# Gated attention layer and ternary-weight feed-forward block with layer norms

A Trainium2 kernel in raw Bass, and a series of changes to it. Each change is traced through the code, then its result is given.

The kernel runs five engine programs in one block, and semaphore counts alone order them. Attention covers 16 batches of 8 head pairs, 128 pair steps, and `LAG`, `FRONT`, `AHEAD`, `FIRST`, `TAIL` and `TAIL_LAST` set the steps at which stages of a pair or batch are issued; the weights of the feed-forward part are meanwhile made ternary in six chunks, one per 16 steps, passing through `F_BANK`. The feed-forward part then handles one batch as a unit: at unit step k it runs `stats` for unit k, `up` for k-2, `sum`, `down` and `z` for k-3, and `out` for k-4. PE writes the PSUM banks, ACT applies Silu, squares and the norms, DVE multiplies, subtracts and takes statistics, and Pool makes the low halves of the hidden tiles, the inverse deviations and, for all units but the last, the residual sum. Unit buffers come in pairs indexed by the parity of the unit, and SP stores `res[0]` and `res[1]` as `res_done` and `tile_done` rise.

## The inputs

The reference program's inputs, by name, type and shape:

~~~text
L0_attn_x: float32 [16, 256, 256]
L0_attn_Wq: float32 [2048, 256]
L0_attn_Wkv: float32 [256, 256]
L0_attn_Wkvh: float32 [32, 256]
L0_attn_Wg: float32 [32, 256]
L0_attn_Wout: float32 [256, 2048]
L0_ffn_w_gate_up: float32 [2048, 256]
L0_ffn_w_proj: float32 [256, 1024]
~~~

## The kernel

This version passes the check below. Parts that the changes do not touch are left out, as marked.

~~~python
from contextlib import ExitStack
import numpy as np
import concourse.bass as bass
from concourse import mybir
F32 = mybir.dt.float32
F32R = mybir.dt.float32r
BF16 = mybir.dt.bfloat16
ACT = mybir.ActivationFunctionType
ALU = mybir.AluOpType
AX = mybir.AxisListType
P = 128
BATCH, N, E = 16, 256, 256
H, D = 16, 128
FF = 4 * E
GROUP = 64
LN_EPS = 1e-5
RMS_EPS = float(np.finfo(np.float32).eps)
ROPE_BASE = 10000.0
NT = N // P
ET = E // P
TILES = BATCH * NT
HP = 2
PAIRS = H // HP
STEPS = BATCH * PAIRS
FT = FF // P
MASKED = -1e30
ARENA = 15360
LAG = dict(project=0, cos=0, swap=0, key=0, rope=1, score=1, softmax=2, turn=3, value=4, out=5)
DRAIN = LAG["out"] + 3
VH_STEP = 1
FRONT = dict(turn=0, split=0, split_lo=1, keys=1, gates=2, gates_one=2, key_swap=2, key_cos=3, key_sin=3, key_rope=4,
             decay_a=3, decay_b=4, coef=5, weigh=5, sum=6, store=6, values=5, values_hi=6, values_lo=6, vh=7)
AHEAD = dict(stats_a=3, stats_b=4, invert=5, bias=6, norm_a=6, norm_b=7)
FIRST = dict(stats_a=0, stats_b=0, invert=0, bias=1, norm_a=1, norm_b=1, turn=2, split=2, split_lo=3, keys=3, gates=4,
             gates_one=4, key_swap=4, key_cos=5, key_sin=5, key_rope=6, decay_a=5, decay_b=5, coef=5, weigh=5, sum_late=5,
             store=6, values=5, values_hi=6, values_lo=6, vh=7)
TAIL = dict(copy=5, stats=7, invert=7, bias=8, norm_a=11, norm_b=12, add=14)
TAIL_LAST = dict(copy=5, stats=6, invert=6, bias=7, norm_a=7, norm_b=7, add=7)
FLAG = dict(stats=0, norm=1, turn=1, up=2, sum=3, down=3, z=3, out=4)
FDRAIN = FLAG["out"]
FLEAD = 8
FSTART = PAIRS + 1
FC = 2
WSTEP = dict(cast=1, sum=2, scale=3, above=8, below=10, decide=15, sign=16, change=16, finish=17, turn=23, copy=23,
             store_chunk=23, next_load=13)
CHUNKS = 6
ROUND = 2 * PAIRS
ROWS_STEP = 1
KH_LEAD = 2
PLACE_DVE = {PAIRS - 6: 0, PAIRS - 4: 1, PAIRS - 2: 2, PAIRS: 3}
PLACE_POOL = {PAIRS: 4, PAIRS + 1: 5}
def sandwich_kernel(nc, x, wq, wkv, wkvh, wg, wout, wgu, wproj, rope, out):
    ctx = ExitStack()
    with ctx:
        def sb(name, shape, dt=F32):
            return ctx.enter_context(nc.sbuf_tensor(name, shape, dt))
        def sem(name):
            return ctx.enter_context(nc.semaphore(name))
        X = sb("X", [P, TILES, E])
# ... lines 60 to 106 left out
        T = [carve(HP, 3 * P) for _ in range(2)]
# ... lines 108 to 129 left out
        QF = 4
# ... lines 131 to 179 left out
        rows_dram = nc.dram_tensor("w_rows", [CHUNKS + 1, P, FF], F32, kind="Internal").ap()
        tern_dram = nc.dram_tensor("w_tern_t", [CHUNKS, P, FF // 2], F32, kind="Internal").ap()
        kh_dram = nc.dram_tensor("kh_rows", [BATCH, H, N], F32, kind="Internal").ap()
        psum = ctx.enter_context(nc.psum_tensor("psum", [P, 8, 512], F32))
        bank = [psum[:, i, :] for i in range(8)]
        Q_BANK, O_BANK, Y_BANK, F_BANK = bank[0], bank[5], bank[6], bank[7]
        S_BANK, PT_BANK = bank[1:3], bank[3:5]
        Z_BANK = [bank[4], bank[6]]
# ... lines 188 to 220 left out
        x2_stats, x2_aggr, x2_eps, x2_neg, x2_inv, x2_biased, x2_norm, x2_turned, x2_hi_done, x2_lo_done = (
            sem(f"x2_{k}") for k in ("stats", "aggr", "eps", "neg", "inv", "biased", "norm", "turned", "hi_done",
                                     "lo_done"))
        gate_ready, up_ready, gate_silu, h_ready, h_squared, ht_hi_done, ht_lo_done = (
            sem(k) for k in ("gate_ready", "up_ready", "gate_silu", "h_ready", "h_squared", "ht_hi_done", "ht_lo_done"))
        h_added, h_summed, sum_ready, z_floored, z_ready = (
            sem(k) for k in ("h_added", "h_summed", "sum_ready", "z_floored", "z_ready"))
        z_stats, z_aggr, z_eps, z_neg, z_inv, z_biased, z_norm, res_done = (
            sem(k) for k in ("z_stats", "z_aggr", "z_eps", "z_neg", "z_inv", "z_biased", "z_norm", "res_done"))
        tile_done = sem("tile_done")
        stored = [sem(f"stored{i}") for i in range(2)]
        block = ctx.enter_context(nc.Block())
        def at_least(eng, s, value):
            if not (isinstance(value, int) and value <= 0):
                eng.wait_ge(s, value)
        def pair_at(g0, s, lag):
            g = g0 + (s - lag)
            if isinstance(g0, int) and not 0 <= g < STEPS:
                return None
            return g, (s - lag) % PAIRS, s < lag
        def front_at(g0, s, stage):
            if g0 == 0 and FIRST.get(stage) == s:
                return PAIRS
            if g0 + 2 * PAIRS < STEPS and AHEAD.get(stage) == s:
                return g0 + 2 * PAIRS
            if 0 < g0 and g0 + PAIRS < STEPS and FRONT.get(stage) == s:
                return g0 + PAIRS
# ... lines 248 to 251 left out
            if TAIL[stage] % PAIRS == s and g0 >= (back + 1) * PAIRS and (g0 < STEPS or back):
                return g0 - (back + 1) * PAIRS
        def head_count(g, j):
            return g * HP + (j + 1)
        def chunk_at(g0, s, stage):
            at = g0 + s - PAIRS - WSTEP[stage]
            if at % ROUND == 0 and 0 <= at < CHUNKS * ROUND:
                return PAIRS + at
        def chunks_turned(c0):
            return min(CHUNKS, max(0, (c0 - PAIRS - ROUND) // ROUND))
        def chunks_done(c0, of=1):
            return (c0 + PAIRS) * of
        def over_batches(eng, batch):
            for g0 in range(0, STEPS, PAIRS):
                batch(g0, g0 // PAIRS % 2, PAIRS)
            batch(STEPS, 0, DRAIN)
        def unit_at(u0, s, lag):
            u = u0 + (s - lag)
            if isinstance(u0, int) and not 0 <= u < BATCH:
                return None
            return u, (s - lag) % 2
        def last_unit(u):
            return isinstance(u, int) and u == BATCH - 1
        def early_unit_step(g0, s, step):
            if isinstance(g0, int) and g0 + s >= STEPS - PAIRS + FSTART:
                step(0, g0 + s - (STEPS - PAIRS + FSTART))
        def over_units(eng, step):
            for s in range(PAIRS + DRAIN - FSTART, FLEAD):
                step(0, s)
            for u in range(FLEAD, BATCH, 2):
                for s in range(2):
                    step(u, s)
            for s in range(FDRAIN):
                step(BATCH, s)
        def place_at(g0, s, where):
            if isinstance(g0, int) and g0 + s >= STEPS - PAIRS:
                return where.get(g0 + s - (STEPS - PAIRS))
        def x_tiles(g0):
            return x_batch(g0, NT * E // PAIRS)
        def x_batch(u, size=NT * E):
            flat = X[:, :, :].rearrange("p t e -> p (t e)")
            return flat[:, bass.ds(u * size, NT * E)].rearrange("p (t e) -> p t e", e=E)
        turn_banks = (0, 1, 3, 4, 5, 6, 2, 3, 4, 5, 6, 3, 4, 5, 6, 5, 6, 6)
        LATER, LATER_STEPS = 2 + QF // 2, (4, 9, 13, 15, 17, 18)
# ... lines 296 to 310 left out
        def is_first(g0, s):
            return isinstance(g0, int) and g0 + s == 0
        def later_turns(g0, s):
            if isinstance(g0, int) and g0 == 0 and s + 1 < len(LATER_STEPS):
                return range(LATER_STEPS[s], LATER_STEPS[s + 1])
            return ()
        @block.sync
        def _(sp):
# ... lines 319 to 352 left out
            def batch(g0, par, steps):
                for s in range(steps):
                    if isinstance(g0, int) and g0 == STEPS - PAIRS and s == 0:
                        sp.wait_ge(wt_in, 16 + 16 * CHUNKS)
                        sp.wait_ge(wt_stored, 16 + 16 * CHUNKS)
                        for c in range(CHUNKS):
                            sp.dma_start(w_final[c], tern_dram[c]).then_inc(wt_back, 16)
                    c0 = front_at(g0, s, "store")
                    if c0 is not None:
                        store_kh(c0, 1 - par)
                    spread_kh(g0, s + KH_LEAD)
                    if isinstance(g0, int) and g0 == 0 and s >= ROWS_STEP and s < ROWS_STEP + CHUNKS:
                        c = min(1 + s - ROWS_STEP, CHUNKS - 1)
                        o, i_ = rows_dram[1 + s - ROWS_STEP], pr_rows[c - (CHUNKS - ET)] if c >= CHUNKS - ET else gu_rows[c]
                        if c < CHUNKS - ET:
                            o = o.rearrange("p (t e) -> p t e", e=E)
                        sp.dma_start(o, i_).then_inc(wt_rows, 16)
                    if isinstance(g0, int) and g0 == 0 and s == PAIRS - 1:
                        sp.wait_ge(w_turned, len(turns))
                        sp.dma_start(w_stage.rearrange("p (t e) -> p t e", e=E), gu_rows[0]).then_inc(wt_in, 16)
                        sp.dma_start(X[:, half:TILES, :], tile_rows[:, half:TILES, :]).then_inc(x_rest, 16)
                    c0 = chunk_at(g0, s, "next_load")
                    if c0 is not None:
                        rows = rows_flat[bass.ds(address(c0 * (P * FF // ROUND) + P * FF // 2), P * FF)]
                        sp.wait_ge(wt_rows, 16 * CHUNKS)
                        sp.dma_start(w_stage, rows.rearrange("(p f) -> p f", f=FF)).then_inc(wt_in, 16)
                    c0 = chunk_at(g0, s, "store_chunk")
                    if c0 is not None:
                        rows = tern_flat[bass.ds(address(c0 * (P * FF // 2 // ROUND) - P * FF // 4), P * FF // 2)]
                        sp.wait_ge(wt_copied, chunks_done(c0) + ROUND)
                        sp.dma_start(rows.rearrange("(p f) -> p f", f=FF // 2), w_turned_bf).then_inc(wt_stored, 16)
            store_kh(0, 0)
# ... lines 385 to 388 left out
            out_rows = out.rearrange("b (t p) e -> p (b t) e", p=P)
            with sp.Fori(0, BATCH - 3, 2) as u:
                for i in range(2):
                    rows = out_rows[:, bass.ds(address((u + i) * NT), NT), :]
                    sp.wait_ge(res_done, u + i + 1)
                    sp.dma_start(rows, res[i]).then_inc(stored[i], 16)
            sp.wait_ge(res_done, BATCH - 1)
            sp.dma_start(out_rows[:, TILES - 2 * NT:TILES - NT, :], res[0]).then_inc(stored[0], 16)
            for t in range(NT):
                sp.wait_ge(*((tile_done, t + 1) if t < NT - 1 else (res_done, BATCH)))
                sp.dma_start(out_rows[:, TILES - NT + t, :], res[1][:, t, :]).then_inc(stored[1], 16)
            sp.wait_ge(stored[0], 16 * BATCH // 2)
            sp.wait_ge(stored[1], 16 * BATCH // 2 + 16)
        @block.gpsimd
        def _(pool):
            nc.gpsimd.memset(minus_half[:, :], -0.5).then_inc(zeroed, 1)
            nc.gpsimd.memset(ident[:, :], 0.0).then_inc(zeroed, 1)
            nc.gpsimd.memset(ident_bf[:, :], 0.0).then_inc(zeroed, 1)
            nc.gpsimd.memset(eps[:, :], LN_EPS).then_inc(zeroed, 1)
# ... lines 408 to 426 left out
            def key_rope(c0, par):
                pool.wait_ge(k_sin_done, c0 + PAIRS)
                pool.wait_ge(k_cos_done, c0 + PAIRS)
                at_least(pool, k_scaled, c0 - PAIRS)
                nc.gpsimd.tensor_tensor(keys[par], k_cos, k_swap, ALU.add).then_inc(k_ready, PAIRS)
            def invert_y(c0):
                pool.wait_ge(ln2_aggr, c0 + PAIRS)
# ... lines 434 to 474 left out
            def split_hidden(u, i, c):
                tiles = slice(c * FC, (c + 1) * FC)
                pool.wait_ge(ht_hi_done, u * (FT // FC) + (c + 1))
                nc.gpsimd.tensor_tensor(ht_lo[i][:, tiles, :], hid[i][:, tiles, :], ht_hi[i][:, tiles, :].bitcast(F32),
                                        ALU.subtract).then_inc(ht_lo_done, 1)
            def invert_x2(u):
# ... lines 481 to 489 left out
                nc.gpsimd.tensor_tensor(x2_bias, x2_minus, x2_rstd, ALU.mult).then_inc(x2_biased, 1)
            def invert_z(u, i):
                pool.wait_ge(z_floored, u + 1)
                pool.wait_ge(z_aggr, u * 2 * NT + 2 * NT)
                at_least(pool, z_norm, u * NT)
                nc.gpsimd.tensor_tensor(z_rstd, z_agg[:, :, 1], z_floor[i], ALU.add).then_inc(z_eps, 1)
                nc.gpsimd.tensor_tensor(z_minus, z_agg[:, :, 0], minus_one, ALU.mult).then_inc(z_neg, 1)
                pool.wait_ge(z_eps, u + 1)
                nc.gpsimd.tensor_tensor(z_rstd, z_rstd, minus_half[:, 0:NT], ALU.pow).then_inc(z_inv, 1)
                pool.wait_ge(z_neg, u + 1)
                pool.wait_ge(z_inv, u + 1)
                nc.gpsimd.tensor_tensor(z_bias, z_minus, z_rstd, ALU.mult).then_inc(z_biased, 1)
            def add_x(u, i):
                pool.wait_ge(z_norm, u * NT + NT)
                at_least(pool, stored[i], (u - i) * 8)
                nc.gpsimd.tensor_tensor(res[i], zn[i], x_batch(u), ALU.add).then_inc(res_done, 1)
            def place_down(g0, s):
                c = place_at(g0, s, PLACE_POOL)
                if c is not None:
                    j = c - (CHUNKS - ET)
                    pool.wait_ge(wt_back, 16 * CHUNKS)
                    pool.wait_ge(q_ready, STEPS)
                    nc.gpsimd.tensor_copy(wpr_t[:, :, j * P:(j + 1) * P],
                                          w_final[c].bitcast(BF16).rearrange("p (f c) -> p f c", c=P)).then_inc(wpr_placed, 1)
            def step(u0, s):
                at = unit_at(u0, s, FLAG["up"])
                if at:
                    split_hidden(*at, 0)
                at = unit_at(u0, s, FLAG["stats"])
                if at:
                    invert_x2(at[0])
                at = unit_at(u0, s, FLAG["up"])
                if at:
                    split_hidden(*at, 1)
                at = unit_at(u0, s, FLAG["out"])
                if at and not last_unit(at[0]):
                    add_x(*at)
                at = unit_at(u0, s, FLAG["z"])
                if at:
                    invert_z(*at)
                at = unit_at(u0, s, FLAG["up"])
                if at:
                    split_hidden(*at, 2)
                    split_hidden(*at, 3)
            def batch(g0, par, steps):
                for s in range(steps):
                    if not is_first(g0, s - 1):
                        queries_sin(g0, s)
                        queries_add(g0, s)
                    normalise(g0, s)
                    scale_keys(g0, par, s)
                    c0 = front_at(g0, s, "invert")
                    if c0 is not None:
                        invert_x(c0)
                    c0 = tail_at(g0, s, "invert")
                    if c0 is not None:
                        invert_y(c0)
                    c0 = front_at(g0, s, "key_sin")
                    if c0 is not None:
                        key_sin(c0)
                    c0 = front_at(g0, s, "key_rope")
                    if c0 is not None:
                        key_rope(c0, 1 - par)
                    c0 = tail_at(g0, s, "add")
                    if c0 is not None:
                        residual(c0)
                    place_down(g0, s)
                    early_unit_step(g0, s, step)
# ... lines 558 to 566 left out
        def _(pe):
            def three_passes(o, pairs_hi_lo, start=True, stop=True, skip=False):
                passes = [ab for ah, al, bh, bl in pairs_hi_lo for ab in ((ah, bh), (ah, bl), (al, bh))]
                for i, (a, b) in enumerate(passes):
# ... lines 571 to 573 left out
            def turn_weight(i):
# ... lines 575 to 593 left out
                for o, i_ in blocks:
                    n = i_.shape[0]
                    last = nc.tensor.transpose(o, i_, ident[0:n, 0:n])
                last.then_inc(w_turned, 1)
            def turn_x(c0, par):
                pe.wait_ge(ln1_done, c0 + PAIRS)
                at_least(pe, vh_copied, c0)
                if chunks_turned(c0):
                    pe.wait_ge(wt_copied, ROUND + ROUND * chunks_turned(c0))
                for k in range(ET):
                    for t in range(NT):
                        last = nc.tensor.transpose(F_BANK[:, k * N + t * P:k * N + (t + 1) * P],
                                                   xn[:, t, k * P:(k + 1) * P], ident[:, :])
                last.then_inc(xt_turned, PAIRS)
            def project_keys(c0, par):
                pe.wait_ge(xt_lo_done, c0 + PAIRS)
# ... lines 610 to 613 left out
            def project_values(c0, par):
                pe.wait_ge(kvw_done, c0 + PAIRS)
                for t in range(NT):
                    last = three_passes(F_BANK[:, t * D:(t + 1) * D], [
                        (xt_hi[par][:, k, t * P:(t + 1) * P], xt_lo[par][:, k, t * P:(t + 1) * P],
                         wkv_hi[:, k, D:2 * D], wkv_lo[:, k, D:2 * D]) for k in range(ET)])
                last.then_inc(v_ready, PAIRS)
            def turn_vh(c0, par):
                pe.wait_ge(cum_done, c0 + PAIRS)
                pe.wait_ge(v_lo_done, c0 + PAIRS)
                for t in range(NT):
                    last = nc.tensor.matmul(F_BANK[:, t * 2 * H:(t + 1) * 2 * H], kv_cum[par][0:2 * H, t * P:(t + 1) * P],
                                            ident[0:2 * H, 0:2 * H], start=True, stop=True)
                last.then_inc(vh_turned, PAIRS)
            def spread_first():
                pe.wait_ge(cum_done, PAIRS)
                for j in range(HP):
                    last = nc.tensor.matmul(S_BANK[0][:, j * N:(j + 1) * N], ident[0:2 * H, j:j + 1].to_broadcast([2 * H, P]),
                                            kv_cum[0][0:2 * H, :], start=True, stop=True, skip_group_check=True)
                last.then_inc(kh_spread, 1)
            def project(g0, par, s):
                at = pair_at(g0, s, LAG["project"])
                if at:
# ... lines 637 to 642 left out
                    for j in range(HP):
                        h = p * HP + j
                        last = three_passes(Q_BANK[:, j * N:(j + 1) * N],
                                            [(wq_hi[:, k, h, :], wq_lo[:, k, h, :], xt_hi[par][:, k, :],
                                              xt_lo[par][:, k, :]) for k in range(ET)])
                    last.then_inc(q_ready, 1)
            def score(g0, par, s):
                at = pair_at(g0, s, LAG["score"])
                if at:
# ... lines 652 to 657 left out
                    for j in range(HP):
# ... lines 659 to 662 left out
                        nc.tensor.matmul(sj[:, 2 * P:3 * P], q[:, j, 0:P], kt[:, j, 0:P], start=False, stop=True,
                                         skip_group_check=True).then_inc(s_ready, 1)
            def turn(g0, par, s):
                at = pair_at(g0, s, LAG["turn"])
                if at:
# ... lines 668 to 720 left out
            def up(u, i, c):
# ... lines 722 to 727 left out
                for half, gone in enumerate((gate_silu, h_ready)):
                    at_least(pe, gone, u * (FT // FC) + (c - 1))
                    for j in range(FC):
                        col = half * FF + (c * FC + j) * P
                        parts = [(k, part[i]) for k in range(ET) for part in (x2_hi, x2_lo)]
                        for n, (k, part) in enumerate(parts):
                            last = nc.tensor.matmul(bank[c % 2 * 2 + half][:, j * N:(j + 1) * N], wgu_t[:, k, col:col + P],
                                                    part[:, k, :], start=n == 0 and j == 0, stop=n == len(parts) - 1,
                                                    skip_group_check=True)
                    last.then_inc((gate_ready, up_ready)[half], 1)
            def sum_tiles(u, i, tiles):
                at_least(pe, z_floored, u)
                for t in range(NT):
                    for f in tiles:
                        last = nc.tensor.matmul(O_BANK[:, t:t + 1], squares[i][:, f, t * P:(t + 1) * P], ones[:, :],
                                                start=t == 0 and f == 0, stop=f == tiles[-1], skip_group_check=True)
                last.then_inc(sum_ready, 1)
            def down(u, i):
                for c in range(FT // FC):
                    if last_unit(u) and c == FT // FC - 1:
                        pe.wait_ge(h_added, u * 2 + 1)
                        pe.wait_ge(h_squared, (u + 1) * (FT // FC))
                        sum_tiles(u, i, [*range(FC), *range(2 * FC, FT)])
                    pe.wait_ge(ht_lo_done, u * (FT // FC) + (c + 1))
                    if c == 0:
                        if isinstance(u, int) and u == 1:
                            pe.wait_ge(y_copied, STEPS)
                        at_least(pe, z_norm, (u - 1) * NT)
                    for t in range(NT):
                        parts = [(f, part[i]) for f in range(c * FC, (c + 1) * FC) for part in (ht_hi, ht_lo)]
                        for n, (f, part) in enumerate(parts):
                            last = nc.tensor.matmul(Z_BANK[i][:, t * E:(t + 1) * E], part[:, f, t * P:(t + 1) * P],
                                                    wpr_t[:, f, :], start=c == 0 and t == 0 and n == 0, stop=f == FT - 1,
                                                    skip_group_check=True)
                last.then_inc(z_ready, 1)
            def step(u0, s):
                at = unit_at(u0, s, FLAG["up"])
                if at:
                    up(*at, 0)
                at = unit_at(u0, s, FLAG["up"])
                if at:
                    up(*at, 1)
                at = unit_at(u0, s, FLAG["down"])
                if at:
                    u, i = at
                    down(u, i)
                    if not last_unit(u):
                        pe.wait_ge(h_summed, u + 1)
                        sum_tiles(u, i, range(FC))
                at = unit_at(u0, s, FLAG["up"])
                if at:
                    up(*at, 2)
                at = unit_at(u0, s, FLAG["turn"])
                if at:
                    u, i = at
                    pe.wait_ge(x2_norm, u * NT + NT)
                    at_least(pe, x2_lo_done, u)
                    for k in range(ET):
                        for t in range(NT):
                            last = nc.tensor.transpose(F_BANK[:, k * N + t * P:k * N + (t + 1) * P],
                                                       x2n[i][:, t, k * P:(k + 1) * P], ident[:, :])
                    last.then_inc(x2_turned, 1)
                at = unit_at(u0, s, FLAG["up"])
                if at:
                    up(*at, 3)
            def batch(g0, par, steps):
                for s in range(steps):
                    turn(g0, par, s)
                    value(g0, par, s)
                    c0 = front_at(g0, s, "vh")
                    if c0 is not None:
                        turn_vh(c0, 1 - par)
                    project(g0, par, s)
                    score(g0, par, s)
                    if is_first(g0, s - VH_STEP):
                        turn_vh(0, 0)
                    c0 = front_at(g0, s, "keys")
                    if c0 is not None:
                        project_keys(c0, 1 - par)
                    weights_turn(g0, s)
                    for i in later_turns(g0, s):
                        turn_weight(i)
                    if is_first(g0, s):
                        spread_first()
                    c0 = front_at(g0, s, "turn")
                    if c0 is not None:
                        turn_x(c0, 1 - par)
                    c0 = front_at(g0, s, "values")
                    if c0 is not None:
                        project_values(c0, 1 - par)
                    if is_first(g0, s):
                        project_values(0, 0)
                    project_out(g0, par, s)
                    early_unit_step(g0, s, step)
# ... lines 822 to 831 left out
        def _(act):
# ... lines 833 to 850 left out
            def split_x(c0, par):
                act.wait_ge(xt_turned, c0 + PAIRS)
                at_least(act, q_ready, c0 - PAIRS)
                nc.scalar.activation(xt_hi[par][:, :, :].rearrange("p k n -> p (k n)"), F_BANK, ACT.Copy)\
                    .then_inc(xt_hi_done, PAIRS)
# ... lines 856 to 921 left out
            def weights_cast(g0, s):
                c0 = chunk_at(g0, s, "cast")
                if c0 is not None:
                    act.wait_ge(wt_in, chunks_done(c0))
                    at_least(act, wt_done, chunks_done(c0) - ROUND)
                    nc.scalar.activation(w_bf, w_stage, ACT.Copy).then_inc(wt_cast, ROUND)
            def weights_copy(g0, s):
                c0 = chunk_at(g0, s, "copy")
                if c0 is not None:
                    act.wait_ge(wt_turned, chunks_done(c0))
                    nc.scalar.activation(w_turned_bf.bitcast(BF16), F_BANK.bitcast(BF16), ACT.Copy).then_inc(wt_copied, ROUND)
            def first_silu(g0, s):
                if isinstance(g0, int) and g0 + s == STEPS + 1:
                    nc.scalar.activation(small3[:, 50:51], minus_one[:, 0:1], ACT.Silu)
            def activate(u, i, c):
                act.wait_ge(gate_ready, u * (FT // FC) + (c + 1))
                at_least(act, h_ready, u * (FT // FC) + (c - 1))
                nc.scalar.activation(sig[c % 2], bank[c % 2 * 2], ACT.Silu).then_inc(gate_silu, 1)
            def high_hidden(u, i, c):
                tiles = slice(c * FC, (c + 1) * FC)
                act.wait_ge(h_ready, u * (FT // FC) + (c + 1))
                at_least(act, z_ready, u - 1)
                nc.scalar.activation(ht_hi[i][:, tiles, :], hid[i][:, tiles, :], ACT.Copy).then_inc(ht_hi_done, 1)
            def square_hidden(u, i, c):
                tiles = slice(c * FC, (c + 1) * FC)
                act.wait_ge(h_ready, u * (FT // FC) + (c + 1))
                at_least(act, sum_ready, u - 1)
                nc.scalar.activation(squares[i][:, tiles, :], hid[i][:, tiles, :], ACT.Square).then_inc(h_squared, 1)
            def norm_x2(u, i):
                act.wait_ge(x2_biased, u + 1)
                at_least(act, x2_turned, u - 1)
                for t in range(NT):
                    nc.scalar.activation(x2n[i][:, t, :], x_batch(u)[:, t, :], ACT.Identity, bias=x2_bias[:, t:t + 1],
                                         scale=x2_rstd[:, t:t + 1]).then_inc(x2_norm, 1)
            def norm_z(u, i):
                act.wait_ge(z_biased, u + 1)
                at_least(act, res_done, u - 1)
                for t in range(NT):
                    nc.scalar.activation(zn[i][:, t, :], Z_BANK[i][:, t * E:(t + 1) * E], ACT.Identity, bias=z_bias[:, t:t + 1],
                                         scale=z_rstd[:, t:t + 1]).then_inc(z_norm, 1)
            def step(u0, s):
                at = unit_at(u0, s, FLAG["out"])
                if at:
                    norm_z(*at)
                at = unit_at(u0, s, FLAG["up"])
                if at:
                    activate(*at, 0)
                    high_hidden(*at, 0)
                    activate(*at, 1)
                    high_hidden(*at, 1)
                at = unit_at(u0, s, FLAG["norm"])
                if at:
                    norm_x2(*at)
                at = unit_at(u0, s, FLAG["up"])
                if at:
                    square_hidden(*at, 0)
                    square_hidden(*at, 1)
                    activate(*at, 2)
                at = unit_at(u0, s, FLAG["turn"])
                if at:
                    u, i = at
                    act.wait_ge(x2_turned, u + 1)
                    at_least(act, up_ready, (u - 1) * (FT // FC))
                    nc.scalar.activation(x2_hi[i][:, :, :].rearrange("p k n -> p (k n)"), F_BANK, ACT.Copy)\
                        .then_inc(x2_hi_done, 1)
                at = unit_at(u0, s, FLAG["up"])
                if at:
                    high_hidden(*at, 2)
                    activate(*at, 3)
                    square_hidden(*at, 2)
                    high_hidden(*at, 3)
                    square_hidden(*at, 3)
            def batch(g0, par, steps):
                for s in range(steps):
                    exponent(g0, s)
                    first_silu(g0, s)
                    c0 = front_at(g0, s, "gates")
                    if c0 is not None:
                        gates(c0)
                    c0 = tail_at(g0, s, "copy")
                    if c0 is not None:
                        copy_y(c0)
                    c0 = front_at(g0, s, "values_hi")
                    if c0 is not None:
                        values_hi(c0, 1 - par)
                    split_o(g0, s)
                    split_pt(g0, par, s)
                    swap(g0, s)
                    c0 = front_at(g0, s, "split")
                    if c0 is not None:
                        split_x(c0, 1 - par)
                    c0 = front_at(g0, s, "key_swap")
                    if c0 is not None:
                        swap_keys(c0)
                    for t, stage in enumerate(("norm_a", "norm_b")):
                        c0 = tail_at(g0, s, stage)
                        if c0 is not None:
                            norm_y(c0, (t,))
                        c0 = front_at(g0, s, stage)
                        if c0 is not None:
                            norm_x(c0, (t,))
                    weights_cast(g0, s)
                    early_unit_step(g0, s, step)
                    for i in later_turns(g0, s):
                        weight_hi(i)
                        if i == LATER_STEPS[0] + 2:
                            copy_first()
                    if is_first(g0, s):
                        values_hi(0, 0)
                    weights_copy(g0, s)
# ... lines 1032 to 1042 left out
        def _(dve):
# ... lines 1044 to 1047 left out
            def weight_lo(i):
                what, hi, lo, b, _ = turns[i]
                o, view = turn_target(what, lo)
                dve.wait_ge(w_hi_done, i + 1)
                nc.vector.tensor_tensor(o, view(bank[b]), turn_target(what, hi)[0].bitcast(F32), ALU.subtract)\
                    .then_inc(w_lo_done, 1)
# ... lines 1054 to 1061 left out
            def gather_x(c0):
                dve.wait_ge(ln1_stats, c0 + PAIRS)
                for t in range(NT):
                    nc.vector.bn_aggr(ln1_agg[:, t, :], ln1_stat[:, t, :]).then_inc(ln1_aggr, PAIRS // NT)
            def bias_x(c0):
                dve.wait_ge(ln1_inv, c0 + PAIRS)
                nc.vector.scalar_tensor_tensor(ln1_bias, ln1_agg[:, :, 0], -1.0, ln1_rstd, ALU.mult, ALU.mult)\
                    .then_inc(ln1_biased, PAIRS)
            def split_x(c0, par):
                dve.wait_ge(xt_hi_done, c0 + PAIRS)
                nc.vector.tensor_tensor(xt_lo[par][:, :, :].rearrange("p k n -> p (k n)"), F_BANK,
                                        xt_hi[par][:, :, :].rearrange("p k n -> p (k n)").bitcast(F32), ALU.subtract)\
                    .then_inc(xt_lo_done, PAIRS)
# ... lines 1075 to 1105 left out
            def values_lo(c0, par):
                dve.wait_ge(v_hi_done, c0 + PAIRS)
                nc.vector.tensor_tensor(vals_lo[par][:, :, :].rearrange("p t d -> p (t d)"), F_BANK[:, 0:N],
                                        vals_hi[par][:, :, :].rearrange("p t d -> p (t d)").bitcast(F32), ALU.subtract)\
                    .then_inc(v_lo_done, PAIRS)
            def copy_vh(c0, par):
                dve.wait_ge(vh_turned, c0 + PAIRS)
                at_least(dve, pt_hi_done, (c0 - PAIRS) * HP)
                nc.vector.tensor_copy(vh_col[par][:, :, :].rearrange("p t h -> p (t h)"), F_BANK[:, 0:NT * 2 * H])\
                    .then_inc(vh_copied, PAIRS)
# ... lines 1116 to 1217 left out
            def weights_change(g0, s):
                c0 = chunk_at(g0, s, "change")
                if c0 is not None:
                    dve.wait_ge(wt_signed, chunks_done(c0))
                    nc.vector.tensor_tensor(w_signs, w_signs, w_bf, ALU.subtract).then_inc(wt_changed, ROUND)
            def weights_finish(g0, s):
                c0 = chunk_at(g0, s, "finish")
                if c0 is not None:
                    dve.wait_ge(wt_changed, chunks_done(c0))
                    nc.vector.tensor_tensor(w_tern, w_bf, w_signs, ALU.add).then_inc(wt_done, ROUND)
            def place_up(g0, s):
                c = place_at(g0, s, PLACE_DVE)
                if c is not None:
                    dve.wait_ge(wt_back, 16 * CHUNKS)
                    dve.wait_ge(q_ready, STEPS - PAIRS + 2 * c + 2)
                    nc.vector.tensor_copy(wgu_t[:, :, c * 512:(c + 1) * 512].rearrange("p k (t c) -> p t k c", c=P),
                                          w_final[c].bitcast(BF16).rearrange("p (t k c) -> p t k c", k=ET, c=P))\
                        .then_inc(wgu_placed, 1)
            def multiply(u, i, c):
                tiles = slice(c * FC, (c + 1) * FC)
                dve.wait_ge(gate_silu, u * (FT // FC) + (c + 1))
                dve.wait_ge(up_ready, u * (FT // FC) + (c + 1))
                at_least(dve, ht_lo_done, (u - 1) * (FT // FC))
                at_least(dve, h_squared, (u - 1) * (FT // FC))
                nc.vector.tensor_tensor(hid[i][:, tiles, :].rearrange("p f n -> p (f n)"), sig[c % 2], bank[c % 2 * 2 + 1],
                                        ALU.mult).then_inc(h_ready, 1)
            def add_squares(u, i, c):
                a, b = (squares[i][:, (c + k) * FC:(c + k + 1) * FC, :] for k in range(2))
                dve.wait_ge(h_squared, u * (FT // FC) + (c + 2))
                nc.vector.tensor_tensor(a, a, b, ALU.add).then_inc(h_added, 1)
            def sum_squares(u, i):
                a, b = (squares[i][:, k * FC:(k + 1) * FC, :] for k in (0, 2))
                dve.wait_ge(h_added, u * 2 + 2)
                nc.vector.tensor_tensor(a, a, b, ALU.add).then_inc(h_summed, 1)
            def stats_x2(u):
                dve.wait_ge(x1_done, u * PAIRS + 2 * PAIRS)
# ... lines 1254 to 1257 left out
                for t in range(NT):
                    nc.vector.bn_aggr(x2_agg[:, t, :], x2_stat[:, t, :]).then_inc(x2_aggr, 2)
            def sum_floor(u, i):
                dve.wait_ge(sum_ready, u + 1)
                at_least(dve, z_eps, u - 1)
                nc.vector.tensor_scalar(z_floor[i], O_BANK[:, 0:NT], LN_EPS / FF, LN_EPS * RMS_EPS, ALU.mult, ALU.add)\
                    .then_inc(z_floored, 1)
            def add_x(u, i, t):
                dve.wait_ge(z_norm, u * NT + t + 1)
                if t == 0:
                    dve.wait_ge(stored[i], (u - i) * 8)
                nc.vector.tensor_tensor(res[i][:, t, :], zn[i][:, t, :], x_batch(u)[:, t, :], ALU.add)\
                    .then_inc(tile_done if t < NT - 1 else res_done, 1)
            def stats_z(u, i):
                if last_unit(u):
                    sum_floor(u, i)
                dve.wait_ge(z_ready, u + 1)
                at_least(dve, z_biased, u)
                for t in range(NT):
                    nc.vector.bn_stats(z_stat[:, t, :], Z_BANK[i][:, t * E:(t + 1) * E]).then_inc(z_stats, 1)
                if not last_unit(u):
                    sum_floor(u, i)
                dve.wait_ge(z_stats, u * NT + NT)
                for t in range(NT):
                    nc.vector.bn_aggr(z_agg[:, t, :], z_stat[:, t, :]).then_inc(z_aggr, 2)
            def step(u0, s):
                at = unit_at(u0, s, FLAG["up"])
                if at:
                    multiply(*at, 0)
                at = unit_at(u0, s, FLAG["out"])
                if at and last_unit(at[0]):
                    for t in range(NT):
                        add_x(*at, t)
                at = unit_at(u0, s, FLAG["sum"])
                if at and not last_unit(at[0]):
                    add_squares(*at, 2)
                    sum_squares(*at)
                at = unit_at(u0, s, FLAG["stats"])
                if at:
                    stats_x2(at[0])
                at = unit_at(u0, s, FLAG["up"])
                if at:
                    multiply(*at, 1)
                at = unit_at(u0, s, FLAG["z"])
                if at:
                    stats_z(*at)
                at = unit_at(u0, s, FLAG["up"])
                if at:
                    multiply(*at, 2)
                at = unit_at(u0, s, FLAG["turn"])
                if at:
                    u, i = at
                    dve.wait_ge(x2_hi_done, u + 1)
                    nc.vector.tensor_tensor(x2_lo[i][:, :, :].rearrange("p k n -> p (k n)"), F_BANK,
                                            x2_hi[i][:, :, :].rearrange("p k n -> p (k n)").bitcast(F32), ALU.subtract)\
                        .then_inc(x2_lo_done, 1)
                at = unit_at(u0, s, FLAG["up"])
                if at:
                    add_squares(*at, 0)
                    multiply(*at, 3)
            def batch(g0, par, steps):
                if isinstance(g0, int) and g0 == 0:
                    dve.wait_ge(x_second, 16)
                for s in range(steps):
                    weights_sum(g0, s)
                    weights_above(g0, s)
                    weights_below(g0, s)
                    weights_sign(g0, s)
                    c0 = front_at(g0, s, "split_lo")
                    if c0 is not None:
# ... lines 1328 to 1364 left out
                    c0 = front_at(g0, s, "weigh")
                    if c0 is not None:
                        weigh_kv(c0)
                    c0 = front_at(g0, s, "sum_late")
                    if c0 is not None:
                        sum_kv(c0, 1 - par)
                    c0 = front_at(g0, s, "values_lo")
                    if c0 is not None:
                        values_lo(c0, 1 - par)
                    weights_scale(g0, s)
                    weights_decide(g0, s)
                    weights_change(g0, s)
                    weights_finish(g0, s)
                    split_o(g0, s)
                    if not is_first(g0, s):
                        queries_cos(g0, s)
                    for j in range(HP):
                        split_pt(g0, par, s, j)
                    for j in range(HP):
                        maxima(g0, s, j)
                    if is_first(g0, s - VH_STEP):
                        copy_vh(0, 0)
                    for i in later_turns(g0, s):
                        weight_lo(i)
                    if is_first(g0, s):
                        values_lo(0, 0)
                    place_up(g0, s)
                    early_unit_step(g0, s, step)
            dve.wait_ge(x_first, 16)
            stats_x(0, range(NT))
            gather_x(0)
            bias_x(0)
            weight_lo(0)
            weight_lo(1)
            split_x(0, 0)
            for i in range(2, LATER):
                weight_lo(i)
            dve.wait_ge(tables_in, 16)
            gates_one(0)
            decays(0, 0)
            decays(0, 1)
# ... lines 1406 to 1419 left out
_INS = ["L0_attn_x", "L0_attn_Wq", "L0_attn_Wkv", "L0_attn_Wkvh", "L0_attn_Wg", "L0_attn_Wout", "L0_ffn_w_gate_up",
        "L0_ffn_w_proj"]
def kernel(**inputs):
# ... lines 1423 to 1427 left out
    args = [nc.dram_tensor(name, a.shape, F32, kind="ExternalInput").ap() for name, a in arrays.items()]
    out = nc.dram_tensor("out", (BATCH, N, E), F32, kind="ExternalOutput").ap()
# ... lines 1430 to 1432 left out
~~~

## The check

Each version is built for the chip and then run in the instruction-level simulator with its race detector on. The run must end, and the outputs must be finite and agree with the reference within bounds. A version can fail by a data race (a PSUM bank conflict among them), a semaphore race, a deadlock, NaN or inf, wrong values, a read of memory that it has not written, or a refusal by the build. The simulator fills memory that was never written with NaN and refuses most reads of bytes that still belong to an earlier tile.

## Change 1, to the kernel above

This one passes the check and is taken as given; a later change starts from it.

~~~diff
--- before.py
+++ after.py
@@ -227,7 +227,7 @@
             sem(k) for k in ("h_added", "h_summed", "sum_ready", "z_floored", "z_ready"))
         z_stats, z_aggr, z_eps, z_neg, z_inv, z_biased, z_norm, res_done = (
             sem(k) for k in ("z_stats", "z_aggr", "z_eps", "z_neg", "z_inv", "z_biased", "z_norm", "res_done"))
-        tile_done = sem("tile_done")
+        tile_done, h_folded = sem("tile_done"), sem("h_folded")
         stored = [sem(f"stored{i}") for i in range(2)]
         block = ctx.enter_context(nc.Block())
         def at_least(eng, s, value):
@@ -395,7 +395,7 @@
             sp.wait_ge(res_done, BATCH - 1)
             sp.dma_start(out_rows[:, TILES - 2 * NT:TILES - NT, :], res[0]).then_inc(stored[0], 16)
             for t in range(NT):
-                sp.wait_ge(*((tile_done, t + 1) if t < NT - 1 else (res_done, BATCH)))
+                sp.wait_ge(tile_done, t + 1)
                 sp.dma_start(out_rows[:, TILES - NT + t, :], res[1][:, t, :]).then_inc(stored[1], 16)
             sp.wait_ge(stored[0], 16 * BATCH // 2)
             sp.wait_ge(stored[1], 16 * BATCH // 2 + 16)
@@ -503,6 +503,10 @@
                 pool.wait_ge(z_norm, u * NT + NT)
                 at_least(pool, stored[i], (u - i) * 8)
                 nc.gpsimd.tensor_tensor(res[i], zn[i], x_batch(u), ALU.add).then_inc(res_done, 1)
+            def fold_squares(u, i):
+                pool.wait_ge(h_summed, u + 1)
+                nc.gpsimd.tensor_tensor(squares[i][:, 0, :], squares[i][:, 0, :], squares[i][:, 1, :], ALU.add)\
+                    .then_inc(h_folded, 1)
             def place_down(g0, s):
                 c = place_at(g0, s, PLACE_POOL)
                 if c is not None:
@@ -521,16 +525,24 @@
                 at = unit_at(u0, s, FLAG["up"])
                 if at:
                     split_hidden(*at, 1)
+                at = unit_at(u0, s, FLAG["sum"])
+                if at and not last_unit(at[0]):
+                    fold_squares(*at)
+                at = unit_at(u0, s, FLAG["z"])
+                if at and last_unit(at[0]):
+                    invert_z(*at)
+                at = unit_at(u0, s, FLAG["up"])
+                if at:
+                    split_hidden(*at, 2)
                 at = unit_at(u0, s, FLAG["out"])
                 if at and not last_unit(at[0]):
                     add_x(*at)
+                at = unit_at(u0, s, FLAG["up"])
+                if at:
+                    split_hidden(*at, 3)
                 at = unit_at(u0, s, FLAG["z"])
-                if at:
+                if at and not last_unit(at[0]):
                     invert_z(*at)
-                at = unit_at(u0, s, FLAG["up"])
-                if at:
-                    split_hidden(*at, 2)
-                    split_hidden(*at, 3)
             def batch(g0, par, steps):
                 for s in range(steps):
                     if not is_first(g0, s - 1):
@@ -771,12 +783,14 @@
                 if at:
                     u, i = at
                     down(u, i)
-                    if not last_unit(u):
-                        pe.wait_ge(h_summed, u + 1)
-                        sum_tiles(u, i, range(FC))
                 at = unit_at(u0, s, FLAG["up"])
                 if at:
                     up(*at, 2)
+                at = unit_at(u0, s, FLAG["sum"])
+                if at and not last_unit(at[0]):
+                    u, i = at
+                    pe.wait_ge(h_folded, u + 1)
+                    sum_tiles(u, i, (0,))
                 at = unit_at(u0, s, FLAG["turn"])
                 if at:
                     u, i = at
@@ -960,15 +974,15 @@
                     nc.scalar.activation(zn[i][:, t, :], Z_BANK[i][:, t * E:(t + 1) * E], ACT.Identity, bias=z_bias[:, t:t + 1],
                                          scale=z_rstd[:, t:t + 1]).then_inc(z_norm, 1)
             def step(u0, s):
-                at = unit_at(u0, s, FLAG["out"])
-                if at:
-                    norm_z(*at)
                 at = unit_at(u0, s, FLAG["up"])
                 if at:
                     activate(*at, 0)
                     high_hidden(*at, 0)
                     activate(*at, 1)
                     high_hidden(*at, 1)
+                at = unit_at(u0, s, FLAG["out"])
+                if at:
+                    norm_z(*at)
                 at = unit_at(u0, s, FLAG["norm"])
                 if at:
                     norm_x2(*at)
@@ -1267,7 +1281,7 @@
                 if t == 0:
                     dve.wait_ge(stored[i], (u - i) * 8)
                 nc.vector.tensor_tensor(res[i][:, t, :], zn[i][:, t, :], x_batch(u)[:, t, :], ALU.add)\
-                    .then_inc(tile_done if t < NT - 1 else res_done, 1)
+                    .then_inc(tile_done, 1)
             def stats_z(u, i):
                 if last_unit(u):
                     sum_floor(u, i)
~~~

## Change 2, to the kernel above

~~~diff
--- before.py
+++ after.py
@@ -258,7 +258,7 @@
             if at % ROUND == 0 and 0 <= at < CHUNKS * ROUND:
                 return PAIRS + at
         def chunks_turned(c0):
-            return min(CHUNKS, max(0, (c0 - PAIRS - ROUND) // ROUND))
+            return min(CHUNKS, max(0, c0 - PAIRS - WSTEP["turn"] + ROUND - 1 - PAIRS + ROUND) // ROUND - 1)
         def chunks_done(c0, of=1):
             return (c0 + PAIRS) * of
         def over_batches(eng, batch):
@@ -278,7 +278,7 @@
         def over_units(eng, step):
             for s in range(PAIRS + DRAIN - FSTART, FLEAD):
                 step(0, s)
-            for u in range(FLEAD, BATCH, 2):
+            with eng.Fori(FLEAD, BATCH - 1, 2) as u:
                 for s in range(2):
                     step(u, s)
             for s in range(FDRAIN):
~~~

The change rewrites the formula of `chunks_turned` and turns the Python loop over units in `over_units` into an `eng.Fori` loop. Two things are to be checked: whether `chunks_turned` gives `turn_x` a valid and sufficient `wt_copied` wait for every `c0`, the smallest included, and whether `step` with a symbolic `u` emits the same units, buffers and wait counts as the unrolled loop.

With `WSTEP["turn"]` = 23, `ROUND` = 16 and `PAIRS` = 8 the sum inside `max` is c0 - 8. For c0 of 0, 8 or 16 the quotient is 0 and the result -1; `if chunks_turned(c0)` accepts it, and the wait is for 16 - 16 = 0, which any count meets. At 24 and 32 the result is 0, at 40 it is 1, at 120 it is 6. `chunk_at` turns chunk n at step 31 + 16n, and `turn_x` for c0 above 8 runs at step c0 - 8, so those are exactly the chunks turned before it.

`Fori(FLEAD, BATCH - 1, 2)` gives u = 8, 10, 12, 14, as the range did. With two values of s, k runs from 8 to 15, so the lags 0 to 4 reach units 4 to 15, all in bounds. Buffers come from `(s - lag) % 2`, a Python number equal to the unit's parity because u is even.

`last_unit` guards only lags 3 and 4, whose units here end at 12, so its answer of False for a symbolic u is right. The counts in `at_least` become expressions in u, positive throughout.

Verdict: it passes the check.

Result: the version passed the check.

## Change 3, on top of change 1

~~~diff
--- before.py
+++ after.py
@@ -1289,8 +1289,6 @@
                 at_least(dve, z_biased, u)
                 for t in range(NT):
                     nc.vector.bn_stats(z_stat[:, t, :], Z_BANK[i][:, t * E:(t + 1) * E]).then_inc(z_stats, 1)
-                if not last_unit(u):
-                    sum_floor(u, i)
                 dve.wait_ge(z_stats, u * NT + NT)
                 for t in range(NT):
                     nc.vector.bn_aggr(z_agg[:, t, :], z_stat[:, t, :]).then_inc(z_aggr, 2)
@@ -1329,6 +1327,9 @@
                 if at:
                     add_squares(*at, 0)
                     multiply(*at, 3)
+                at = unit_at(u0, s, FLAG["z"])
+                if at and not last_unit(at[0]):
+                    sum_floor(*at)
             def batch(g0, par, steps):
                 if isinstance(g0, int) and g0 == 0:
                     dve.wait_ge(x_second, 16)
~~~

The change moves DVE's `sum_floor` for all units but the last from the middle of `stats_z` to the end of `step`. Two things are to be checked: whether nothing that DVE waits for before the new place depends on that unit's `z_floored`, and whether `z_floored` still rises once per unit, in unit order, before `sum_tiles` overwrites `O_BANK`.

At step k DVE now issues `multiply` 2, the `x2_lo` subtraction, `add_squares(*at, 0)` and `multiply` 3 before `sum_floor` of unit k-3. `multiply` handles unit k-2, and its `ht_lo_done` and `h_squared` waits of 4(k-3) concern units up to k-4. `up` 3 stands behind `sum_tiles` of unit k-3 on PE, whose `at_least(pe, z_floored, u)` asks for k-3, a count that step k-1 completed. Pool asks for the new count, k-2, only in `invert_z`, which closes its step after `split_hidden(*at, 3)`. The `z_biased` that it yields is wanted by `norm_z` and `stats_z` of step k+1. DVE therefore arrives at `sum_floor`.

Units 0 to 14 are floored at the ends of steps 3 to 17, and unit 15 inside `stats_z` at step 18: one increment each, ascending. `sum_floor` waits for `sum_ready` of u+1 and raises `z_floored` after reading `O_BANK[:, 0:NT]`. PE's sums of unit u+1 wait for `z_floored` of u+1, so they cannot replace columns still unread.

Verdict: it passes the check.

Result: the version passed the check.

## Change 4, on top of change 3

~~~diff
--- before.py
+++ after.py
@@ -1281,7 +1281,7 @@
                 if t == 0:
                     dve.wait_ge(stored[i], (u - i) * 8)
                 nc.vector.tensor_tensor(res[i][:, t, :], zn[i][:, t, :], x_batch(u)[:, t, :], ALU.add)\
-                    .then_inc(tile_done, 1)
+                    .then_inc(tile_done if t < NT - 1 else res_done, 1)
             def stats_z(u, i):
                 if last_unit(u):
                     sum_floor(u, i)
~~~

The change makes DVE's `add_x` for the last unit increment `res_done` for its final tile and `tile_done` only for the tile before. Two things are to be checked: whether `tile_done` reaches each count that SP's `sp.wait_ge(tile_done, t + 1)` asks for, and whether the added `res_done` increment leaves every other wait on `res_done` satisfied at the right time.

DVE's `add_x` runs for unit 15 alone, with t = 0 and t = 1, so `tile_done` now ends at 1. SP's `sp.wait_ge(tile_done, t + 1)` asks for 2 at t = 1, a wait that is never met and a fault of its own. It stands behind `sp.wait_ge(res_done, BATCH - 1)` in SP's program, and a stall shows only when everything is at rest, so the earlier wait is judged first.

`res_done` gets 15 increments from Pool, for units 0 to 14, and now one from DVE. At step 18 Pool issues `invert_z` of unit 15 ahead of `add_x` of unit 14. `invert_z` raises `z_biased` to 16, `norm_z` then raises `z_norm` to 32, and DVE's `add_x` waits for that and for `stored[1]` of 112, the stores of the odd units 1 to 13. Neither depends on Pool's `add_x` of unit 14.

DVE's increment can thus find the count at 14 and lift it to 15. SP's wait passes while `res[0]` is unfinished, and SP may store it: either engine can meet that wait.

Verdict: it fails with a semaphore race.

Result: the version failed with a semaphore race.

~~~text
SemaphoreRace: SP (I-430) waits for semaphore $218 res_done >= 15, which can be met by Pool (I-2653) (incremented it to 15) and also by DVE (I-20425) (incremented it to 16): on hardware the wait may pass after either.
~~~

## Change 5, to the kernel above

~~~diff
--- before.py
+++ after.py
@@ -1275,8 +1275,6 @@
                 at_least(dve, z_biased, u)
                 for t in range(NT):
                     nc.vector.bn_stats(z_stat[:, t, :], Z_BANK[i][:, t * E:(t + 1) * E]).then_inc(z_stats, 1)
-                if not last_unit(u):
-                    sum_floor(u, i)
                 dve.wait_ge(z_stats, u * NT + NT)
                 for t in range(NT):
                     nc.vector.bn_aggr(z_agg[:, t, :], z_stat[:, t, :]).then_inc(z_aggr, 2)
@@ -1315,6 +1313,9 @@
                 if at:
                     add_squares(*at, 0)
                     multiply(*at, 3)
+                at = unit_at(u0, s, FLAG["z"])
+                if at and not last_unit(at[0]):
+                    sum_floor(*at)
             def batch(g0, par, steps):
                 if isinstance(g0, int) and g0 == 0:
                     dve.wait_ge(x_second, 16)
~~~

The change moves DVE's `sum_floor` for all units but the last out of `stats_z` to the end of `step`, after `multiply(*at, 3)`. Two things are to be checked: whether DVE can reach the new place while Pool waits for `z_floored` in `invert_z` ahead of `split_hidden` 2 and 3, and whether `O_BANK` keeps each unit's sums until `sum_floor` reads them.

At step k Pool issues `split_hidden` 0 and 1 of unit k-2, `add_x`, then `invert_z` of unit k-3, which waits for `z_floored` of k-2; splits 2 and 3 stand behind it. By then `ht_lo_done` is 4(k-2) + 2. DVE's `multiply` 2 and 3 on unit k-2 ask `ht_lo_done` for 4(k-3) only. Their other inputs come from `up` 2 and 3 and `activate` 2 and 3. PE passes `down` of unit k-3 on splits finished in Pool's step k-1, and `sum_tiles` on `h_summed` and a `z_floored` of k-3 from DVE's step k-1. ACT's `norm_z` of unit k-4 needs `z_biased` of k-3, also from step k-1. None needs splits 2 and 3, so DVE arrives at `sum_floor` and releases Pool.

`sum_tiles` writes `O_BANK[:, t:t + 1]` and raises `sum_ready`; `sum_floor` waits for u+1 of it, reads both columns and raises `z_floored`. The next unit's `sum_tiles` waits for `z_floored` of u+1 before its first matmul. Unit 15 is still floored in `stats_z`, after unit 14 at the end of step 17.

Verdict: it passes the check.

Result: the version passed the check.
